# A change to a kernel

A Trainium2 kernel in Tile. Each change is traced through the code before it is run; then its result is given, and at the end why.

## The inputs

The reference program's inputs, by name, type and shape:

~~~text
L0_attn_x: float32 [8, 512, 128]
L0_attn_time_maa_x: float32 [1, 1, 128]
L0_attn_time_maa: float32 [4, 1, 1, 128]
L0_attn_time_maa_w1: float32 [128, 128]
L0_attn_time_maa_w2: float32 [4, 128, 32]
L0_attn_time_decay: float32 [1, 1, 128]
L0_attn_time_decay_w1: float32 [64, 128]
L0_attn_time_decay_w2: float32 [128, 64]
L0_attn_time_aaaaa: float32 [1, 1, 128]
L0_attn_time_aaa_w1: float32 [16, 128]
L0_attn_time_aaa_w2: float32 [128, 16]
L0_attn_time_kkk_w1: float32 [16, 128]
L0_attn_time_kkk_w2: float32 [128, 16]
L0_attn_gate_w1: float32 [128, 128]
L0_attn_gate_w2: float32 [128, 128]
L0_attn_time_misc_a: float32 [1, 1, 128]
L0_attn_ma_w1: float32 [16, 128]
L0_attn_ma_w2: float32 [128, 16]
L0_attn_time_misc_k: float32 [1, 1, 128]
L0_attn_mk_w1: float32 [16, 128]
L0_attn_mk_w2: float32 [128, 16]
L0_attn_receptance: float32 [128, 128]
L0_attn_key_w: float32 [128, 128]
L0_attn_value: float32 [128, 128]
L0_attn_output: float32 [128, 128]
L0_attn_ln_w: float32 [128]
L0_attn_ln_b: float32 [128]
L0_attn_time_faaaa: float32 [128]
L0_ffn_Wr: float32 [48, 128]
L0_ffn_W1: float32 [48, 4, 128, 128]
L0_ffn_b1: float32 [48, 4, 128]
L0_ffn_W2: float32 [48, 4, 128, 32]
L0_ffn_b2: float32 [48, 4, 32]
L1_attn_Wq: float32 [256, 128]
L1_attn_Wk: float32 [256, 128]
L1_attn_Wv: float32 [128, 128]
L1_attn_Wo: float32 [128, 128]
L1_ffn_Wg: float32 [128, 8]
L1_ffn_W1: float32 [8, 128, 512]
L1_ffn_b1: float32 [8, 512]
L1_ffn_W2: float32 [8, 512, 128]
L1_ffn_b2: float32 [8, 128]
L2_attn_qkv_w: float32 [128, 384]
L2_attn_qkv_b: float32 [384]
L2_attn_out_w: float32 [128, 128]
L2_attn_out_b: float32 [128]
L2_attn_g_attn: float32 [128]
L2_attn_b_attn: float32 [128]
L2_attn_g1: float32 [128]
L2_attn_b1: float32 [128]
L2_attn_g2: float32 [128]
L2_attn_b2: float32 [128]
L2_attn_w_ctx: float32 [128, 128]
L2_attn_w_x: float32 [128, 128]
L2_attn_b_inl: float32 [128]
L2_attn_ff_w1: float32 [128, 512]
L2_attn_ff_b1: float32 [512]
L2_attn_ff_w2: float32 [512, 128]
L2_attn_ff_b2: float32 [128]
L2_ffn_w1_w: float32 [512, 128]
L2_ffn_w1_s: float32 [512]
L2_ffn_w2_w: float32 [512, 128]
L2_ffn_w2_s: float32 [512]
L2_ffn_h1_w: float32 [512, 512]
L2_ffn_h1_s: float32 [512]
L2_ffn_h2_w: float32 [512, 512]
L2_ffn_h2_s: float32 [512]
L2_ffn_w3_w: float32 [128, 512]
L2_ffn_w3_s: float32 [128]
L3_attn_W_in: float32 [128, 812]
L3_attn_W_out: float32 [256, 128]
L3_attn_dt_bias: float32 [4]
L3_attn_B_bias: float32 [4, 128]
L3_attn_C_bias: float32 [4, 128]
L3_attn_B_norm_w: float32 [128]
L3_attn_C_norm_w: float32 [128]
L3_attn_D: float32 [4]
L3_ffn_Wq: float32 [128, 128]
L3_ffn_Wk: float32 [128, 128]
L3_ffn_Wv: float32 [128, 128]
L3_ffn_Wo: float32 [128, 128]
L3_ffn_Wff: float32 [128, 128]
~~~

## The kernel

This version passes the check below. Parts that the changes do not touch are left out, as marked.

~~~python
from contextlib import ExitStack, contextmanager
from itertools import chain
import numpy as np
import concourse.bass as bass
import concourse.tile as tile
from concourse import mybir
from concourse.masks import make_identity
F32 = mybir.dt.float32
BF16 = mybir.dt.bfloat16
I32 = mybir.dt.int32
U32 = mybir.dt.uint32
AF = mybir.ActivationFunctionType
ALU = mybir.AluOpType
AX = mybir.AxisListType
PSUM = bass.MemoryType.PSUM
DRAM = bass.MemoryType.DRAM
P = 128
B = 8
T = 512
C = 128
N = B * T
NT = N // P
JT = T // P
H = 16
LAG = 2
# ... lines 26 to 31 left out
        self.parts, self.at, self.n = [], {}, 0
    def add(self, name, a, row=0):
        assert a.ndim == 2 and row + a.shape[0] <= P
        self.parts.append((a, row, self.n))
        self.at[name] = (row, a.shape[0], self.n, a.shape[1])
# ... lines 37 to 44 left out
        self.t, self.at = tile_, at
# ... lines 46 to 52 left out
def bc(ap, axis, n):
    a = ap.unsqueeze(axis)
    shape = list(a.shape)
    shape[axis] = n
    return a.to_broadcast(shape)
class Kern:
    def __init__(self, ctx, tc):
        self.ctx, self.tc, self.nc = ctx, tc, tc.nc
        nc = self.nc
        self.pers = ctx.enter_context(tc.tile_pool(name="pers", bufs=1))
        self.ps = None
        self.dram = ctx.enter_context(tc.tile_pool(name="dram", bufs=1, space=DRAM))
        self.ident = self.pers.tile([P, P], F32, name="ident")
# ... lines 66 to 70 left out
    def banks(self, name, **bufs):
        with self.tc.tile_pool(name=name, bufs=1, space=PSUM) as pool:
            old, self.ps = self.ps, (pool, bufs)
            yield
            self.ps = old
    def psum(self, tag, shape):
        pool, bufs = self.ps
        return pool.tile(list(shape), F32, tag=tag, name=tag, bufs=bufs[tag])
    def pa(self, shape=(P, 512)):
        return self.psum("pa", shape)
    def pf(self, shape=(P, 512)):
        return self.psum("pf", shape)
    def pu(self, n):
        return self.psum("pu", (P, n, 512))
    def evac(self, out, in_):
        self.n_evac += 1
        if self.n_evac % 2:
            self.nc.scalar.copy(out, in_)
        else:
            self.nc.vector.tensor_copy(out, in_)
# ... lines 91 to 98 left out
    def layernorm(self, pool, x, xn, eps, nt=NT, group=8):
        nc = self.nc
        s1 = pool.tile([P, nt], F32, name="ln_s1")
        ss = pool.tile([P, nt], F32, name="ln_ss")
        for g in range(0, nt, group):
            sl = slice(g, g + group)
            nc.vector.tensor_reduce(s1[:, sl], x[:, sl, :], AX.X, ALU.add)
            nc.vector.tensor_scalar(s1[:, sl], s1[:, sl], 1.0 / C, None, ALU.mult)
            nc.vector.tensor_tensor(xn[:, sl, :], x[:, sl, :], bc(s1[:, sl], 2, C), ALU.subtract)
            sq = pool.tile([P, group, C], F32, name="ln_sq")
            nc.scalar.activation(sq, xn[:, sl, :], AF.Square)
            nc.vector.tensor_reduce(ss[:, sl], sq, AX.X, ALU.add)
        std = pool.tile([P, nt], F32, name="ln_std")
        nc.scalar.activation(std, ss, AF.Sqrt, bias=eps, scale=1.0 / C)
        nc.vector.reciprocal(std, std)
        for g in range(0, nt, group):
            sl = slice(g, g + group)
            nc.vector.tensor_tensor(xn[:, sl, :], xn[:, sl, :], bc(std[:, sl], 2, C), ALU.mult)
    def to_features(self, src, dst, nt=NT, scale=None, bias=None):
        nc = self.nc
        for g in range(0, nt, 4):
            ps = self.psum("pa" if "pa" in self.ps[1] else "pf", (P, 4, P))
            for i in range(4):
                nc.tensor.transpose(ps[:, i, :], src[:, g + i, :], self.ident)
            out = dst[:, g * P : (g + 4) * P]
            flat = ps.rearrange("p a b -> p (a b)")
            if scale is not None:
                nc.vector.tensor_scalar(out, flat, scale, bias, ALU.mult, ALU.add)
            else:
                self.evac(out, flat)
# ... lines 129 to 151 left out
    def score(self, kT, qT, g, i0, n_heads, c0, m, q0, pu, stop=True):
# ... lines 153 to 157 left out
    def weigh(self, po, va, at_, i0, n_heads, q0, first, last):
        m = T - q0
        for i in range(n_heads):
            o = slice((i0 + i) * 32, (i0 + i) * 32 + 32)
            self.nc.tensor.matmul(
                po[o, q0:], va[:, i, :], at_[:, i, 0:m], start=first, stop=last
            )
    def normalize(self, pool, out, po, count=None, more=None):
        nc = self.nc
        oT = pool.tile([P, T], F32, name="oT_n")
        self.evac(oT, po)
        ps = self.pf((P, JT, P))
# ... lines 170 to 185 left out
        bufs = [pool.tile([P, JT, H, 32], F32, name=f"{name}{i}") for i in range(2)]
# ... lines 187 to 191 left out
    def project(self, pool, src, w, out, bias=None):
        nc = self.nc
        sT = pool.tile([P, JT * P], F32, name="proj_t")
        self.to_features(src, sT, nt=JT)
        ps = self.pf((P, JT, C))
# ... lines 197 to 221 left out
    one = np.zeros((P, 1), np.float32)
    one[96] = 1.0
# ... lines 224 to 234 left out
    one = np.zeros((64, 1), np.float32)
    one[48] = 1.0
# ... lines 237 to 256 left out
def layer0(k, x, A, at):
# ... lines 258 to 261 left out
    with ExitStack() as ctx:
# ... lines 263 to 266 left out
        xT = cp.tile([P, B, T + 1], F32, name="xT0")
# ... lines 268 to 371 left out
        with tc.tile_pool(name="l0a", bufs=2) as tp, tc.tile_pool(name="l0a1", bufs=1) as tp1:
            xn = tp1.tile([P, NT, C], F32, name="xn0")
# ... lines 374 to 429 left out
        ep = pool("l0e", 2)
        bp = pool("l0b", 1)
        up = pool("l0u", 2)
        def experts(ne=2):
# ... lines 434 to 465 left out
            def output(e):
                py = pys[e] = k.pf((P, 2, P))
# ... lines 468 to 472 left out
                yT = yTs[e] = ep.tile([P, P], F32, name="yT0")
                nc.scalar.activation(yT, py[:, 0, :], AF.Identity, bias=cn["b2"][:, e : e + 1])
            def add(e):
                py = pys.pop(e)
# ... lines 477 to 546 left out
        for jt in range(JT):
# ... lines 548 to 593 left out
            mu = bp.tile([P, P], F32, name="mu")
# ... lines 595 to 615 left out
            for b0 in range(0, B, 4):
                oT = oTs[:, b0 : b0 + 4, :]
# ... lines 618 to 625 left out
    with tc.tile_pool(name="l0z", bufs=2) as zp:
# ... lines 627 to 631 left out
def pack1(i):
# ... lines 633 to 638 left out
    one = np.zeros((4, 2, 16, 2), np.float32)
# ... lines 640 to 652 left out
def choose1(k, cn, xT, idx, gate):
    nc, tc = k.nc, k.tc
    M = E1 * NT
    with tc.tile_pool(name="ch", bufs=1) as pool, tc.tile_pool(name="ch2", bufs=2) as pool2:
        tl = lambda name, shape, dt=F32: pool.tile([P, *shape], dt, name=name)
        ps = k.pa((P, NT, E1))
# ... lines 659 to 698 left out
        ps = k.pa()
# ... lines 700 to 749 left out
            slots = pool2.tile([P, P], F32, name="slots")
# ... lines 751 to 757 left out
class Layer1:
    def __init__(self, k, cp, x, A, at):
# ... lines 760 to 764 left out
        self.xT = cp.tile([P, N], F32, name="xT1")
        self.s = cp.tile([P, NT, C], F32, name="s1")
        self.idx = cp.tile([P, E1, 8], I32, name="idx1")
        self.gate = cp.tile([P, E1, 8], F32, name="gate1")
        self.va2 = [cp.tile([P, JT, H * 9 + 23], F32, name=f"va1{i}") for i in range(2)]
# ... lines 770 to 772 left out
        with tc.tile_pool(name="l1a", bufs=2) as tp, tc.tile_pool(name="l1a1", bufs=1) as tp1:
            xn = tp1.tile([P, NT, C], F32, name="xn1")
# ... lines 775 to 783 left out
        self.qp, self.sp, self.yp = pool("l1q", 2), pool("l1s", LAG + 2), pool("l1y", 2)
# ... lines 785 to 787 left out
    def choice_and_experts(self):
# ... lines 789 to 791 left out
        with k.tc.tile_pool(name="l1w", bufs=2) as wp, k.tc.tile_pool(name="l1e", bufs=2) as ep:
            for e in range(E1):
# ... lines 794 to 814 left out
                for hf in range(2):
                    hT.append(ep.tile([P, 4, 512], F32, name="hT1"))
# ... lines 817 to 824 left out
                for hf in range(2):
                    po = k.pa((P, 4, C))
# ... lines 827 to 843 left out
    def begin(self, b):
        k, nc, cn, qp, xT = self.k, self.k.nc, self.cn, self.qp, self.xT
        q = self.q[b] = {}
        tk = slice(b * T, (b + 1) * T)
        q["qT"] = qp.tile([P, 4, T], F32, name="qT1")
        q["kT"] = qp.tile([P, 2, T], F32, name="kT1")
        for t in range(2):
            ts = slice(t * P, (t + 1) * P)
            ps = k.pa()
            nc.tensor.matmul(ps, cn["Wk"][:, ts], xT[:, tk], start=True, stop=True)
            k.evac(q["kT"][:, t, :], ps)
            yield
            ps = k.pa()
            nc.tensor.matmul(ps, cn["Wq"][:, ts], xT[:, tk], start=True, stop=True)
            for v in range(2):
                own = cn["own"][:, v : v + 1]
                if v:
                    nc.vector.tensor_scalar(q["qT"][:, 2 * t + v, :], ps, own, None, ALU.mult)
                else:
                    nc.scalar.activation(q["qT"][:, 2 * t + v, :], ps, AF.Copy, scale=own)
            yield
        V = qp.tile([P, JT, C], F32, name="V1", bufs=1)
        ps = k.pa((P, JT, C))
        for j in range(JT):
            t0 = (b * JT + j) * P
            nc.tensor.matmul(ps[:, j, :], xT[:, t0 : t0 + P], cn["Wv"], start=True, stop=True)
        nc.vector.tensor_copy(V, ps)
        nc.gpsimd.tensor_copy(
            self.by_head(self.va2[b % 2])[:, :, :, 0:8], V.rearrange("p j (h d) -> p j h d", d=8)
        )
        yield
        ps = k.pa((P, JT, C))
        nc.tensor.matmul(ps, k.half_causal, V, start=True, stop=False)
        for j in range(JT - 1):
            nc.tensor.matmul(
                ps[:, j + 1 :, :], k.half, bc(V[:, j, :], 1, JT - 1 - j), start=False, stop=(j == JT - 2)
            )
        q["hb"] = qp.tile([P, JT, C], F32, name="hb1")
        k.evac(q["hb"], ps)
        q["yb"] = self.yp.tile([P, JT, C], F32, name="yb1")
        yield
# ... lines 885 to 889 left out
        for i, pu in pairs:
# ... lines 891 to 896 left out
        for i, pu in pairs:
# ... lines 898 to 902 left out
    def sums(self, b, g, kc, at_):
        k, nc, q = self.k, self.k.nc, self.q[b]
        va = self.va2[b % 2]
        if kc == 0:
            q["po"] = k.pf()
        po = q["po"]
# ... lines 909 to 914 left out
        if kc == JT - 1:
            q["oT"] = self.yp.tile([P, T], F32, name="oT1")
            k.evac(q["oT"], po)
    def group(self, b, g):
        k, nc, cn, yp, q = self.k, self.k.nc, self.cn, self.yp, self.q[b]
        oT = q["oT"]
        ps = k.pa((P, JT, P))
# ... lines 922 to 924 left out
        of = lambda a: a.rearrange("p t (a i v d) -> p t a i v d", a=2, i=4, v=2)[:, :, g // 2, :, g % 2, :]
# ... lines 926 to 937 left out
        ps = k.pa((P, JT, C))
# ... lines 939 to 942 left out
def layer1(k, x, A, at):
    nc, tc = k.nc, k.tc
    with ExitStack() as ctx:
        ctx.enter_context(k.banks("l1p", pu=2, pf=1, pa=3))
        pool = lambda name, bufs=1: ctx.enter_context(tc.tile_pool(name=name, bufs=bufs))
        L = Layer1(k, pool("l1c"), x, A, at)
        work = ExitStack()
        L.pools(lambda name, bufs: work.enter_context(tc.tile_pool(name=name, bufs=bufs)))
        work.enter_context(tc.manual_schedule(engines={mybir.EngineType.PE}))
        units = [(b, g, kc) for b in range(B) for g in range(4) for kc in range(JT)]
        for _ in L.begin(0):
            pass
        side = L.choice_and_experts()
        held = {}
        front = back = iter(())
        for u in range(len(units) + LAG):
            if u < len(units):
                b, g, kc = units[u]
# ... lines 961 to 965 left out
            if u >= LAG:
                wb, wg, wk = units[u - LAG]
# ... lines 968 to 971 left out
        for _ in chain(back, side):
# ... lines 973 to 981 left out
def pack2(i):
# ... lines 983 to 988 left out
    one = np.zeros((4, 32, 2), np.float32)
    for v in range(2):
        one[:, v * 8 : v * 8 + 8, v] = 1.0
    one = one.reshape(P, 2)
# ... lines 993 to 1019 left out
class BySequence:
    def layernorm(self, x, xn):
        nc = self.k.nc
        s1 = self.sp2.tile([P, JT], F32, name="s1")
        nc.vector.tensor_reduce(s1, x, AX.X, ALU.add)
        nc.vector.tensor_scalar(s1, s1, 1.0 / C, None, ALU.mult)
        nc.vector.tensor_tensor(xn, x, bc(s1, 2, C), ALU.subtract)
        r, v = self.rms(xn, JT, 1e-5)
        nc.vector.tensor_tensor(xn, xn, bc(r, 2, C), ALU.mult)
        return r, v
    def power(self, v):
        r = self.sp2.tile(list(v.shape), F32, name="rs")
        self.k.nc.gpsimd.tensor_tensor(r, v, self.k.minus_half.to_broadcast(list(v.shape)), ALU.pow)
        return r
    def rms(self, x, n, eps, floor=False):
        nc = self.k.nc
        sq = self.tp.tile([P, n, C], F32, name="sq", bufs=1)
        nc.scalar.activation(sq, x, AF.Square)
        ss = self.sp2.tile([P, n], F32, name="ss")
        nc.vector.tensor_reduce(ss, sq, AX.X, ALU.add)
        if floor:
            nc.vector.tensor_scalar(ss, ss, eps * eps, None, ALU.max)
        else:
            nc.vector.tensor_scalar(ss, ss, 1.0 / C, eps, ALU.mult, ALU.add)
        return self.power(ss), ss
class Layer2(BySequence):
    def __init__(self, k, ctx, x, A, at):
# ... lines 1047 to 1061 left out
        self.va2 = [cp.tile([P, JT, H * 9 + 23], F32, name=f"va2{i}") for i in range(2)]
# ... lines 1063 to 1068 left out
        self.sp2 = pool("p", 2)
        self.tp = pool("t", 2)
        self.ep = pool("e", LAG + 2)
# ... lines 1072 to 1075 left out
    def begin(self, b):
        k, nc, cn, tp = self.k, self.k.nc, self.cn, self.tp
        q = self.q[b] = {}
        bt = slice(b * JT, (b + 1) * JT)
        xn = q["xn"] = tp.tile([P, JT, C], F32, name="xn2", bufs=3)
# ... lines 1081 to 1090 left out
        q["xT"] = tp.tile([P, T], F32, name="xT2", bufs=1)
# ... lines 1092 to 1094 left out
        k.to_features(h, xa, nt=JT, scale=cn["g_attn"], bias=cn["b_attn"])
        nc.gpsimd.tensor_tensor(xn, xn, bc(cn["out_b"], 1, JT), ALU.add)
        yield
        q["qT"] = tp.tile([P, 4, T], F32, name="qT2")
        q["kT"] = tp.tile([P, 2, T], F32, name="kT2")
# ... lines 1100 to 1110 left out
                    nc.vector.tensor_scalar(q["qT"][:, g, :], ps, own, bq, ALU.mult, ALU.add)
# ... lines 1112 to 1114 left out
        ps = k.pa((P, JT, C))
# ... lines 1116 to 1123 left out
    def ffn(self, b):
        k, nc, fn, tp = self.k, self.k.nc, self.fn, self.tp
# ... lines 1126 to 1138 left out
        for n in ("h1", "h2"):
            src, hA = hA, hid()
# ... lines 1141 to 1148 left out
        ps = k.pa((P, JT, C))
# ... lines 1150 to 1157 left out
    def strip_scores(self, a, b, g, c0, m, q0, pu, i0, stop=True):
        for n in range(2):
            r = slice((i0 + n) * 32, (i0 + n) * 32 + 32)
            self.k.nc.tensor.matmul(pu[:, n, 0:m], a[r, c0 : c0 + P], b[r, q0 : q0 + m], start=True, stop=stop)
    def maxima(self, b, g, qt):
        k, nc, q = self.k, self.k.nc, self.q[b]
        qT, kT = q["qT"][:, g, :], q["kT"][:, g // 2, :]
        m = (qt + 1) * P
        pairs = [(i, k.pu(2)) for i in (0, 2)]
        for i, pu in pairs:
            self.strip_scores(qT, kT, g, qt * P, m, 0, pu, i, stop=False)
        for i, pu in pairs:
            for w in range(2):
                nc.tensor.matmul(pu[:, w, qt * P : m], k.ident_b, k.neg_b, start=False, stop=True)
        for i, pu in pairs:
            top = self.mpad[g % 2][:, qt, :].rearrange("p (i c) -> p i c", c=32)
            nc.vector.tensor_reduce(top[:, i : i + 2, 16], pu[:, :, 0:m], AX.X, ALU.max)
    def put_maxima(self, b, g):
        k, nc, qT = self.k, self.k.nc, self.q[b]["qT"][:, g, :]
        ps = k.pa((P, JT, P))
        for t in range(JT):
            nc.tensor.transpose(ps[:, t, :], self.mpad[g % 2][:, t, :], k.ident)
        nc.vector.tensor_tensor(qT, qT, ps.rearrange("p a b -> p (a b)"), ALU.add)
    def weights(self, b, g, kc):
        k, nc, q = self.k, self.k.nc, self.q[b]
        m = T - kc * P
        at_ = self.ep.tile([P, 4, T], F32, name="at2")
        pairs = [(i, k.pu(2)) for i in (0, 2)]
        for i, pu in pairs:
            self.strip_scores(q["kT"][:, g // 2, :], q["qT"][:, g, :], g, kc * P, m, kc * P, pu, i)
        for i, pu in pairs:
            nc.scalar.activation(at_[:, i : i + 2, 0:m], pu[:, :, 0:m], AF.Exp, scale=8.0**-0.5)
        k.causal(at_[:, :, 0:P], 4)
        return at_
    def sums(self, b, g, kc, at_):
        k, nc, cn, tp, q = self.k, self.k.nc, self.cn, self.tp, self.q[b]
        va = self.va2[b % 2]
        if kc == 0:
            q["po"] = k.pf()
        po = q["po"]
        heads = [8 * (g // 2) + 2 * i + g % 2 for i in range(4)]
        for i, h in enumerate(heads):
            nc.tensor.matmul(
                po[i * 32 : i * 32 + 32, kc * P :], va[:, kc, h * 9 : h * 9 + 32], at_[:, i, 0 : T - kc * P],
                start=(kc == 0), stop=(kc == JT - 1),
            )
        if kc == JT - 1:
            q["oT"] = tp.tile([P, T], F32, name="oT2")
            k.evac(q["oT"], po)
    def group(self, b, g):
        k, nc, cn, tp, q = self.k, self.k.nc, self.cn, self.tp, self.q[b]
        oT = q["oT"]
        ps = k.pa((P, JT, P))
        for qt in range(JT):
            nc.tensor.transpose(ps[:, qt, :], oT[:, qt * P : (qt + 1) * P], k.ident)
        v = ps.rearrange("p t (h d) -> p t h d", d=32)
        den = self.sp2.tile([P, JT, 4], F32, name="den2")
        nc.vector.reciprocal(den, v[:, :, :, 8])
# ... lines 1216 to 1221 left out
        k.to_features(q["yb"], sT, nt=JT)
        yield
        ps = k.pa((P, JT, C))
        for j in range(JT):
            nc.tensor.matmul(ps[:, j, :], sT[:, j * P : (j + 1) * P], cn["out_w"], start=True, stop=True)
        nc.vector.tensor_tensor(q["xn"], q["xn"], ps, ALU.add)
        ps = k.pa()
        nc.tensor.matmul(ps, cn["out_w"], sT, start=True, stop=True)
        q["ctx"] = tp.tile([P, T], F32, name="ctx2")
        nc.scalar.activation(q["ctx"], ps, AF.Identity, bias=self.out_bc, scale=100.0)
        yield
    def rest(self, b):
        k, nc, cn, tp, q = self.k, self.k.nc, self.cn, self.tp, self.q.pop(b)
        xn = q["xn"]
        h = tp.tile([P, JT, C], F32, name="hr2", bufs=1)
        X = [tp.tile([P, T], F32, name=f"X2_{i}") for i in range(2)]
        self.layernorm(xn, h)
        yield
        yield
        k.to_features(h, X[0], nt=JT, scale=self.g1[:, 0:1], bias=self.g1[:, 1:2])
        yield
        for it in range(ITERS):
            now, then = X[it % 2], X[1 - it % 2]
            ps = k.pa()
            nc.tensor.matmul(ps, cn["w_ctx"], q["ctx"], start=True, stop=False)
            nc.tensor.matmul(ps, cn["w_x"], now, start=False, stop=True)
            u = tp.tile([P, T], F32, name="u2")
            nc.scalar.activation(u, ps, AF.Tanh, bias=cn["b_inl"], scale=0.01)
# ... lines 1250 to 1255 left out
        last, hT = X[ITERS % 2], X[1 - ITERS % 2]
        ps = k.pa((P, JT, P))
        for j in range(JT):
            nc.tensor.transpose(ps[:, j, :], last[:, j * P : (j + 1) * P], k.ident)
        nc.vector.scalar_tensor_tensor(xn, ps, 0.01, xn, ALU.mult, ALU.add)
        self.layernorm(xn, h)
        yield
        yield
        k.to_features(h, hT, nt=JT, scale=cn["g2"], bias=cn["b2"])
        nc.gpsimd.tensor_tensor(xn, xn, bc(cn["ff_b2"], 1, JT), ALU.add)
        yield
        hid = tp.tile([P, 4, T], F32, name="hid2", bufs=3)
        for o in range(4):
            ps = k.pa()
            nc.tensor.matmul(ps, cn["ff_w1"][:, o * P : (o + 1) * P], hT, start=True, stop=True)
            nc.scalar.activation(hid[:, o, :], ps, AF.Gelu, bias=cn["ff_b1"][:, o : o + 1])
        yield
        ps = k.pa((P, JT, C))
# ... lines 1274 to 1279 left out
        nc.vector.tensor_tensor(xn, xn, ps, ALU.add)
        f = q["f"]
        th = tp.tile([P, JT, C], F32, name="th2")
        nc.scalar.activation(th, f, AF.Tanh, scale=0.5)
        nc.vector.scalar_tensor_tensor(th, th, 1.0, f, ALU.add, ALU.mult)
        nc.vector.scalar_tensor_tensor(th, th, 0.5, xn, ALU.mult, ALU.mult)
# ... lines 1286 to 1288 left out
def layer2(k, x, A, at):
    with ExitStack() as ctx:
        ctx.enter_context(k.banks("l2p", pu=2, pf=1, pa=3))
        L = Layer2(k, ctx, x, A, at)
        units = [(b, g, kc) for b in range(B) for g in range(4) for kc in range(JT)]
        held = {}
        ctx.enter_context(k.tc.manual_schedule(engines={mybir.EngineType.PE}))
        for _ in L.begin(0):
            pass
        AHEAD = JT + 1
        for u in range(AHEAD):
            L.maxima(*units[u])
        for _ in L.ffn(0):
            pass
        L.put_maxima(0, 0)
        U = 4 * JT
        front = back = iter(())
        for u in range(len(units) + LAG):
            b, n = divmod(u, U)
            if u < len(units):
                held[u] = L.weights(*units[u])
            next(back, None)
            if n == 1 and b + 1 < B:
                front = chain(L.begin(b + 1), L.ffn(b + 1))
            if u % JT == JT - 1 and u + 1 < len(units):
                L.put_maxima(*units[u + 1][0:2])
            next(front, None)
            if u + AHEAD < len(units):
                L.maxima(*units[u + AHEAD])
            next(back if u % 2 else front, None)
            if u >= LAG:
                wb, g, kc = units[u - LAG]
                L.sums(wb, g, kc, held.pop(u - LAG))
                if kc == JT - 1:
                    back = chain(L.group(wb, g), back)
                    if g == 3:
                        back = chain(back, L.rest(wb))
        for _ in back:
            pass
HM, HP = 4, 64
NA = 32
# ... lines 1330 to 1332 left out
def pack3(i):
# ... lines 1334 to 1336 left out
    p.add("zx", w[:, 0:512])
# ... lines 1338 to 1346 left out
    p.add("kq", rows(np.concatenate([g("B_bias").ravel(), g("C_bias").ravel()])))
    p.add("kqT", np.concatenate([g("B_bias").reshape(HM, C), g("C_bias").reshape(HM, C)]).T)
# ... lines 1349 to 1360 left out
    return (p.at, q.at), {"c3": p.array(), "f3": q.array()}
def softplus(nc, pool, x):
    shape = list(x.shape)
    tl = lambda name: pool.tile(shape, F32, name=name)
# ... lines 1365 to 1370 stand in the diff
    nc.vector.tensor_tensor(q, z, z, ALU.mult)
    nc.vector.tensor_scalar(p, q, 1.0 / 17, None, ALU.mult)
    for n in range(15, 1, -2):
        nc.vector.scalar_tensor_tensor(p, p, 1.0 / n, q, ALU.add, ALU.mult)
    nc.vector.scalar_tensor_tensor(p, p, 1.0, z, ALU.add, ALU.mult)
    nc.vector.tensor_scalar(x, x, 0.0, None, ALU.max)
    nc.vector.scalar_tensor_tensor(x, p, 2.0, x, ALU.mult, ALU.add)
class Layer3:
    def __init__(self, k, ctx, x, A, at, out):
        self.k, self.x, self.out = k, x, out
        nc, tc = k.nc, k.tc
        self.pool = lambda name, bufs=1: ctx.enter_context(tc.tile_pool(name="l3" + name, bufs=bufs))
# ... lines 1383 to 1387 left out
        nc.vector.tensor_scalar(u[:, 0:HM], cn["kqT"][:, HM:], cn["nwT"][:, 0:1], None, ALU.mult)
        nc.vector.tensor_scalar(u[:, HM:], cn["kqT"][:, 0:HM], cn["nwT"][:, 1:2], None, ALU.mult)
        self.wm = cp.tile([P, 2 * HM], F32, name="wm3")
        ps = k.pa()
# ... lines 1392 to 1394 left out
        kq = cn["kq"].rearrange("p (a h n) -> p a h n", a=2, h=HM)
        prod = cp.tile([P, HM, C], F32, name="bb3")
        nc.vector.tensor_tensor(prod, kq[:, 0], kq[:, 1], ALU.mult)
        self.bb = cp.tile([P, HM], F32, name="bbs3")
        nc.vector.tensor_reduce(self.bb, prod, AX.X, ALU.add)
        self.own = cp.tile([P, 4], F32, name="own3")
        nc.vector.tensor_scalar(self.own, self.fn["own"], float(C) ** -0.5, None, ALU.mult)
        self.va2 = [cp.tile([P, JT, C + 24], F32, name=f"va3{i}") for i in range(2)]
        for t in self.va2:
            nc.gpsimd.memset(t, 0.0)
        self.sp2 = self.pool("p", 2)
        self.tp = self.pool("t", 2)
        self.ap = self.pool("a", 1)
# ... lines 1408 to 1443 stand in the diff
        q["kT"] = tp.tile([P, T], F32, name="kT3")
        q["V"] = tp.tile([P, JT, C], F32, name="V3")
# ... lines 1446 to 1451 stand in the diff
            if v % 2:
                nc.vector.tensor_scalar(q["qT"][:, v, :], ps, self.own[:, v : v + 1], None, ALU.mult)
            else:
                nc.scalar.activation(q["qT"][:, v, :], ps, AF.Copy, scale=self.own[:, v : v + 1])
        yield
# ... lines 1457 to 1463 stand in the diff
        yield from self.parameters(q)
    def parameters(self, q):
        k, nc, cn, tp, ap = self.k, self.k.nc, self.cn, self.tp, self.ap
        xT = q["xT"]
        flat = lambda a: a.rearrange("p a b -> p (a b)")
        sm = lambda name, *shape: self.sp2.tile([P, *shape], F32, name=name)
        par = sm("par3", JT, NPAR + 4 + 2 * HM)
        raw = ap.tile([P, JT, 2, C], F32, name="raw3")
        for jt in range(JT):
            o = slice(jt * P, (jt + 1) * P)
            ps = k.pa()
            nc.tensor.matmul(ps[:, 0 : 256 + NPAR], xT[:, o], cn["bcp"], start=True, stop=True)
            c0 = 256 + NPAR
            nc.tensor.matmul(ps[:, c0 + 4 : c0 + 4 + 2 * HM], xT[:, o], self.wm, start=True, stop=True)
# ... lines 1478 to 1495 stand in the diff
        nc.vector.tensor_scalar(a, a, 1e-4, -1.0, ALU.max, ALU.mult)
        v = {n: sm(n + "3", JT, HM) for n in ("adt", "c", "d", "ell", "ein", "eout", "eall", "coef")}
        nc.vector.tensor_tensor(v["adt"], a, dt, ALU.mult)
        nc.vector.tensor_tensor(v["d"], dt, beta[:, 0], ALU.mult)
        nc.vector.tensor_tensor(v["coef"], dt, beta[:, 1], ALU.mult)
        nc.vector.tensor_tensor(v["c"], v["coef"], v["d"], ALU.add)
        yield
        ps = k.pa((P, 3, JT * HM))
        for n, tri in enumerate((k.upto, k.above, k.ones)):
            nc.tensor.matmul(ps[:, n, :], tri, flat(v["adt"]), start=True, stop=True)
# ... lines 1506 to 1513 stand in the diff
        for jt in range(JT):
            for w in range(2):
# ... lines 1516 to 1521 stand in the diff
        nc.vector.tensor_reduce(dot, prod, AX.X, ALU.add)
        meet = par[:, :, NPAR + 4 :].rearrange("p j (a h) -> p j a h", a=2)
        nc.vector.tensor_tensor(meet, meet, bc(rv, 3, HM), ALU.mult)
        kqd = sm("kqd3", JT, HM)
        nc.vector.tensor_tensor(kqd, meet[:, :, 0, :], meet[:, :, 1, :], ALU.add)
        nc.vector.tensor_tensor(kqd, kqd, bc(dot, 2, HM), ALU.add)
# ... lines 1528 to 1533 stand in the diff
        for j in range(JT - 1):
            nc.tensor.matmul(
                ps[:, j + 1 :, :], k.ones, bc(src[:, j, :], 1, JT - 1 - j), start=False, stop=(j == JT - 2)
            )
        theta = ps.rearrange("p a b -> p (a b)")
        n = ap.tile([P, W], F32, name="turns3")
        nc.vector.tensor_scalar(n, theta, 1.0 / (2.0 * np.pi), ROUND, ALU.mult, ALU.add)
# ... lines 1541 to 1546 stand in the diff
        nc.vector.tensor_scalar(t, t, lim, -lim, ALU.min, ALU.max)
        sin, cos = (tp.tile([P, JT, HM, NA], F32, name=nm) for nm in ("sin3", "cos3"))
        of = lambda a: a.rearrange("p j h n -> p (j h n)")
# ... lines 1550 to 1577 stand in the diff
        ps = k.pa((P, HM, P))
        for h in range(HM):
# ... lines 1580 to 1603 stand in the diff
            nc.tensor.matmul(ps[:, h, :], kqT[:, 0, h, :], kqT[:, 1, h, :], start=True, stop=True)
        nc.vector.tensor_tensor(E, E, ps, ALU.mult)
        state = q["state"]
        if jt < JT - 1:
            ph = k.pa((P, HM, HP))
            for h in range(HM):
                nc.tensor.matmul(ph[:, h, :], kq[:, 0, h, :], xe[:, h, :], start=True, stop=True)
            new = tl("state3", HM, HP)
            if state is None:
                nc.vector.tensor_copy(new, ph)
            else:
                nc.vector.tensor_tensor(new, state, bc(v["eall"][:, jt, :], 2, HP), ALU.mult)
                nc.vector.tensor_tensor(new, new, ph, ALU.add)
            q["state"] = new
        yield
# ... lines 1619 to 1629 stand in the diff
        nc.vector.tensor_tensor(yf, yf, z, ALU.mult)
        yield
        ps = k.pa((P, 2, P))
        for w in range(2):
# ... lines 1634 to 1647 stand in the diff
        for i in range(4):
            c0 = (4 * i + g) * 8
            nc.tensor.matmul(
# ... lines 1651 to 1670 stand in the diff
        ps = k.pa((P, JT, C))
        for jt in range(JT):
            for w in range(2):
                nc.tensor.matmul(
                    ps[:, jt, :], q["yT"][:, w, jt, :], cn["W_out"][:, w * C : (w + 1) * C],
                    start=(w == 0), stop=(w == 1),
                )
        nc.scalar.copy(s, ps)
        yield
        z = tp.tile([P, JT, C], F32, name="zo3", bufs=1)
        ps = k.pa((P, JT, C))
        for qt in range(JT):
            for g in range(4):
                nc.tensor.matmul(
                    ps[:, qt, :], q["oT"][:, g, qt * P : (qt + 1) * P], fn["Wo"][:, g * C : (g + 1) * C],
# ... lines 1686 to 1709 stand in the diff
        nc.vector.tensor_tensor(th, th, self.x[:, bt, :], ALU.add)
        nc.sync.dma_start(self.out.rearrange("(j p) c -> p j c", p=P)[:, bt, :], th)
# ... lines 1712 to 1758 stand in the diff
    k.eps_gn = k.eps_tile(0.00064, "eps_gn")
    k.rsqrt2 = k.eps_tile(0.5**0.5, "rsqrt2")
    k.minus_half = k.eps_tile(-0.5, "minus_half")
    k.half = k.pers.tile([P, P], F32, name="half")
    nc.gpsimd.memset(k.half, 0.5)
    k.half_causal = k.pers.tile([P, P], F32, name="half_causal")
    k.causal(k.half_causal, src=k.half)
# ... lines 1766 to 1776 left out
    nc.vector.tensor_copy(k.ident_b, k.ident)
# ... lines 1778 to 1787 left out
    k.causal(k.upto, src=k.ones)
    k.above = k.pers.tile([P, P], F32, name="above")
# ... lines 1790 to 1794 left out
def blocks(tc, out, A, ats):
    with ExitStack() as ctx:
        k = Kern(ctx, tc)
# ... lines 1798 to 1800 left out
        for layer, at in zip(LAYERS, ats):
            layer(k, x, A, at)
def kernel(**inputs):
# ... lines 1804 to 1807 left out
    def give(name, a):
        a = np.ascontiguousarray(a)
        arrays[f"in_{name}_dram"] = a
        A[name] = nc.dram_tensor(
            f"in_{name}_dram", a.shape, mybir.dt.from_np(a.dtype), kind="ExternalInput"
        ).ap()
    give("x", np.asarray(inputs["L0_attn_x"]).reshape(N, C))
    for pack in PACKS:
        at, big = pack(inputs)
        ats.append(at)
# ... lines 1818 to 1823 left out
    return r.results[0]["out_0_dram"].reshape(B, T, C)
~~~

## The check

Each version is built for the chip and then run in the instruction-level simulator with its race detector on. The run must end, and the outputs must be finite and agree with the reference within bounds. A version can fail by a data race, a semaphore race, a deadlock, NaN or inf, wrong values, a read of memory that it has not written, or a refusal by the build. The simulator fills memory that was never written with NaN and refuses most reads of bytes that still belong to an earlier tile. Tile gives a tile its slot at its first write; tiles of one tag take their slots in the order in which the code first writes them, while other ready work may be reordered; a deadlock over slots is found when the kernel is built.

## Change 1, to the kernel above

~~~diff
--- before.py
+++ after.py
@@ -1365,6 +1365,7 @@
     e, z, q, p = tl("sp_e"), tl("sp_z"), tl("sp_q"), tl("sp_p")
     nc.scalar.activation(e, x, AF.Abs)
     nc.scalar.activation(e, e, AF.Exp, scale=-1.0)
+    yield
     nc.vector.tensor_scalar(z, e, 2.0, None, ALU.add)
     nc.vector.reciprocal(z, z)
     nc.vector.tensor_tensor(z, z, e, ALU.mult)
@@ -1408,36 +1409,44 @@
         self.mp = self.pool("m", 2)
         self.ep = self.pool("e", LAG + 2)
         self.q = {}
-    def layernorm(self, x, xn):
-        k, nc = self.k, self.k.nc
-        s1 = self.sp2.tile([P, JT], F32, name="s1")
-        nc.vector.tensor_reduce(s1, x, AX.X, ALU.add)
-        nc.vector.tensor_scalar(s1, s1, 1.0 / C, None, ALU.mult)
-        nc.vector.tensor_tensor(xn, x, bc(s1, 2, C), ALU.subtract)
-        r = self.rms(xn, JT, 1e-5)
-        nc.vector.tensor_tensor(xn, xn, bc(r, 2, C), ALU.mult)
-    def rms(self, x, n, eps, floor=False):
+    def squares(self, x, n, of):
+        sq = self.tp.tile([P, n, C], F32, name="sq" + of, bufs=1)
+        self.k.nc.scalar.activation(sq, x, AF.Square)
+        return sq
+    def root(self, sq, n, eps, of, floor=False):
         nc = self.k.nc
-        sq = self.tp.tile([P, n, C], F32, name="sq", bufs=1)
-        nc.scalar.activation(sq, x, AF.Square)
-        ss = self.sp2.tile([P, n], F32, name="ss")
+        ss = self.sp2.tile([P, n], F32, name="ss" + of)
         nc.vector.tensor_reduce(ss, sq, AX.X, ALU.add)
         if floor:
             nc.vector.tensor_scalar(ss, ss, eps * eps, None, ALU.max)
         else:
             nc.vector.tensor_scalar(ss, ss, 1.0 / C, eps, ALU.mult, ALU.add)
-        r = self.sp2.tile([P, n], F32, name="rs")
+        r = self.sp2.tile([P, n], F32, name="rs" + of)
         nc.gpsimd.tensor_tensor(r, ss, self.k.minus_half.to_broadcast([P, n]), ALU.pow)
         return r
+    def turned(self, src, dst, copy):
+        k = self.k
+        ps = k.pa((P, JT, P))
+        for i in range(JT):
+            k.nc.tensor.transpose(ps[:, i, :], src[:, i, :], k.ident)
+        copy(dst, ps.rearrange("p a b -> p (a b)"))
     def begin(self, b):
         k, nc, cn, fn, tp = self.k, self.k.nc, self.cn, self.fn, self.tp
-        bt = slice(b * JT, (b + 1) * JT)
+        x = self.x[:, b * JT : (b + 1) * JT, :]
         xn = tp.tile([P, JT, C], F32, name="xn3", bufs=1)
-        self.layernorm(self.x[:, bt, :], xn)
+        s1 = self.sp2.tile([P, JT], F32, name="s1")
+        nc.vector.tensor_reduce(s1, x, AX.X, ALU.add)
+        nc.vector.tensor_scalar(s1, s1, 1.0 / C, None, ALU.mult)
+        nc.vector.tensor_tensor(xn, x, bc(s1, 2, C), ALU.subtract)
+        sq = self.squares(xn, JT, "_b")
+        yield
+        r = self.root(sq, JT, 1e-5, "_b")
+        yield
+        nc.vector.tensor_tensor(xn, xn, bc(r, 2, C), ALU.mult)
         yield
         xT = tp.tile([P, T + 1], F32, name="xT3")
         nc.gpsimd.memset(xT[:, T:], 0.0)
-        k.to_features(xn, xT, nt=JT)
+        self.turned(xn, xT[:, 0:T], nc.scalar.copy)
         yield
         q = self.q[b] = {"xT": xT}
         q["qT"] = tp.tile([P, 4, T], F32, name="qT3")
@@ -1446,6 +1455,7 @@
         ps = k.pa()
         nc.tensor.matmul(ps, fn["Wk"], xT[:, 0:T], start=True, stop=True)
         nc.scalar.copy(q["kT"], ps)
+        yield
         ps = k.pa()
         nc.tensor.matmul(ps, fn["Wq"], xT[:, 0:T], start=True, stop=True)
         for v in range(4):
@@ -1457,7 +1467,7 @@
         ps = k.pa((P, JT, C))
         for jt in range(JT):
             nc.tensor.matmul(ps[:, jt, :], xT[:, jt * P : (jt + 1) * P], fn["Wv"], start=True, stop=True)
-        k.evac(q["V"], ps)
+        nc.scalar.copy(q["V"], ps)
         q["oT"] = tp.tile([P, 4, T], F32, name="oT3", bufs=1)
         q["held"], q["po"] = {}, {}
         yield
@@ -1478,18 +1488,21 @@
             nc.tensor.matmul(ps[:, c0 : c0 + 4], xT[:, jt * P + 1 : (jt + 1) * P + 1], cn["trap"], start=True, stop=True)
             nc.scalar.copy(raw[:, jt].rearrange("p a n -> p (a n)"), ps[:, 0:256])
             nc.vector.tensor_copy(par[:, jt, :], ps[:, 256 : c0 + 4 + 2 * HM])
-            if jt % 2:
-                yield
+            yield
         beta = sm("beta3", 2, JT, HM)
         nc.scalar.activation(beta[:, 0], par[:, :, 8:12], AF.Tanh, scale=0.5)
         nc.scalar.activation(beta[:, 1], par[:, :, NPAR : NPAR + 4], AF.Tanh, scale=0.5)
-        nc.vector.tensor_scalar(beta[:, 0], beta[:, 0], 0.5, 0.5, ALU.mult, ALU.add)
-        nc.vector.tensor_scalar(beta[:, 1], beta[:, 1], -0.5, 0.5, ALU.mult, ALU.add)
+        sq = self.squares(raw.rearrange("p j a n -> p (j a) n"), 2 * JT, "_p")
         sp = sm("sp3", 2, JT, HM)
         dt, a = sp[:, 0], sp[:, 1]
         nc.vector.tensor_tensor(dt, par[:, :, 0:4], bc(cn["dt_bias"], 1, JT), ALU.add)
         nc.vector.tensor_copy(a, par[:, :, 4:8])
-        softplus(nc, self.sp2, sp.rearrange("p a b c -> p (a b c)"))
+        grow = softplus(nc, self.sp2, sp.rearrange("p a b c -> p (a b c)"))
+        next(grow)
+        yield
+        next(grow, None)
+        nc.vector.tensor_scalar(beta[:, 0], beta[:, 0], 0.5, 0.5, ALU.mult, ALU.add)
+        nc.vector.tensor_scalar(beta[:, 1], beta[:, 1], -0.5, 0.5, ALU.mult, ALU.add)
         ad = ap.tile([P, JT, HM, NA], F32, name="ad3")
         nc.vector.tensor_tensor(ad, bc(par[:, :, 12:44], 2, HM), bc(dt, 3, NA), ALU.mult)
         src = ad.rearrange("p j h n -> p j (h n)")
@@ -1506,8 +1519,9 @@
         for n, name in enumerate(("ein", "eout", "eall")):
             nc.scalar.activation(flat(v[name]), ps[:, n, :], AF.Exp)
         nc.vector.tensor_scalar(flat(v["ell"]), ps[:, 0, :], -1.0, None, ALU.mult)
+        r = self.root(sq, 2 * JT, 1e-5, "_p")
+        yield
         nc.vector.tensor_tensor(v["eout"], v["eout"], v["c"], ALU.mult)
-        r = self.rms(raw.rearrange("p j a n -> p (j a) n"), 2 * JT, 1e-5)
         rv = r.rearrange("p (j a) -> p j a", a=2)
         BC = tp.tile([P, JT, 2, C], F32, name="BC3")
         nw = cn["nw"].rearrange("p (a n) -> p a n", n=C)
@@ -1516,6 +1530,7 @@
                 nc.vector.scalar_tensor_tensor(
                     BC[:, jt, w, :], raw[:, jt, w, :], rv[:, jt, w : w + 1], nw[:, w, :], ALU.mult, ALU.mult
                 )
+        yield
         prod = ap.tile([P, JT, C], F32, name="prod3")
         nc.vector.tensor_tensor(prod, BC[:, :, 0, :], BC[:, :, 1, :], ALU.mult)
         dot = sm("dot3", JT)
@@ -1528,6 +1543,7 @@
         nc.vector.tensor_tensor(kqd, kqd, bc(self.bb, 1, JT), ALU.add)
         nc.vector.tensor_tensor(v["coef"], v["coef"], kqd, ALU.mult)
         nc.vector.tensor_tensor(v["coef"], bc(cn["D"], 1, JT), v["coef"], ALU.subtract)
+        yield
         W = JT * HM * NA
         ps = k.pa((P, JT, HM * NA))
         nc.tensor.matmul(ps, k.upto, src, start=True, stop=False)
@@ -1541,6 +1557,7 @@
         nc.vector.tensor_scalar(n, n, -ROUND, None, ALU.add)
         t = ap.tile([P, W], F32, name="angle3")
         nc.vector.scalar_tensor_tensor(t, n, -TWO_PI[0], theta, ALU.mult, ALU.add)
+        yield
         for part in TWO_PI[1:]:
             nc.vector.scalar_tensor_tensor(t, n, -part, t, ALU.mult, ALU.add)
         lim = 3.1415925
@@ -1550,28 +1567,33 @@
         nc.scalar.activation(of(sin), t, AF.Sin)
         nc.scalar.activation(n, t, AF.Sin, scale=0.5)
         nc.scalar.activation(n, n, AF.Square)
+        yield
         nc.vector.tensor_scalar(of(cos), n, -2.0, 1.0, ALU.mult, ALU.add)
         q.update(v=v, BC=BC, sin=sin, cos=cos, state=None)
-        q["yT"] = tp.tile([P, 2, JT, P], F32, name="yT3", bufs=1)
+        q["yT"] = tp.tile([P, 2, JT, P], F32, name="yT3")
     def mixer(self, b, jt):
         k, nc, cn, mp, q = self.k, self.k.nc, self.cn, self.mp, self.q[b]
         v, xT = q["v"], q["xT"]
         tl = lambda name, *shape: mp.tile([P, *shape], F32, name=name)
+        one = lambda name, *shape: mp.tile([P, *shape], F32, name=name, bufs=1)
         ps = k.pa()
         nc.tensor.matmul(ps, xT[:, jt * P : (jt + 1) * P], cn["zx"], start=True, stop=True)
         z = tl("z3", 256)
         nc.scalar.activation(z, ps[:, 0:256], AF.Tanh, scale=0.5)
-        nc.vector.scalar_tensor_tensor(z, z, 1.0, ps[:, 0:256], ALU.add, ALU.mult)
-        xv = tl("xv3", HM, HP)
-        nc.scalar.copy(xv.rearrange("p h d -> p (h d)"), ps[:, 256:512])
-        kq = tl("kq3", 2, HM, C)
+        zx = tl("zx3", 512)
+        nc.scalar.copy(zx, ps)
+        xv = zx[:, 256:].rearrange("p (h d) -> p h d", d=HP)
+        kq = one("kq3", 2, HM, C)
         bias = cn["kq"].rearrange("p (a h n) -> p a h n", a=2, h=HM)
         nc.gpsimd.tensor_tensor(kq, bc(q["BC"][:, jt], 2, HM), bias, ALU.add)
+        yield
+        nc.vector.scalar_tensor_tensor(z, z, 1.0, zx[:, 0:256], ALU.add, ALU.mult)
         sn, cs = (bc(q[n][:, jt], 1, 2) for n in ("sin", "cos"))
         x1, x2 = kq[:, :, :, 0:NA], kq[:, :, :, NA : 2 * NA]
-        t = [tl(f"rope{i}", 2, HM, NA) for i in range(4)]
+        t = [one(f"rope{i}", 2, HM, NA) for i in range(4)]
         for i, (a, r) in enumerate(((x1, cs), (x2, sn), (x1, sn), (x2, cs))):
             nc.vector.tensor_tensor(t[i], a, r, ALU.mult)
+        yield
         nc.vector.tensor_tensor(x1, t[0], t[1], ALU.subtract)
         nc.vector.tensor_tensor(x2, t[2], t[3], ALU.add)
         yield
@@ -1580,24 +1602,24 @@
             nc.tensor.matmul(
                 ps[:, h, :], v["adt"][:, jt, h : h + 1].to_broadcast([P, P]), k.upto, start=True, stop=True
             )
-        E = tl("E3", HM, P)
+        E = one("E3", HM, P)
         for h in range(HM):
             nc.scalar.activation(E[:, h, :], ps[:, h, :], AF.Exp, bias=v["ell"][:, jt, h : h + 1])
         k.causal(E, HM)
-        xc = tl("xc3", HM, HP)
+        xc = one("xc3", HM, HP)
         nc.gpsimd.tensor_tensor(xc, xv, bc(v["c"][:, jt, :], 2, HP), ALU.mult)
         y = tl("y3", HM, HP)
         nc.gpsimd.tensor_tensor(y, xv, bc(v["coef"][:, jt, :], 2, HP), ALU.mult)
         if jt < JT - 1:
-            xe = tl("xe3", HM, HP)
+            xe = one("xe3", HM, HP)
             nc.gpsimd.tensor_tensor(xe, xv, bc(v["eout"][:, jt, :], 2, HP), ALU.mult)
         yield
-        kqT = tl("kqT3", 2, HM, C)
+        kqT = one("kqT3", 2, HM, C)
         for w in range(2):
             ps = k.pa((P, HM, P))
             for h in range(HM):
                 nc.tensor.transpose(ps[:, h, :], kq[:, w, h, :], k.ident)
-            k.evac(kqT[:, w], ps)
+            (nc.vector.tensor_copy if w else nc.scalar.copy)(kqT[:, w], ps)
             yield
         ps = k.pa((P, HM, P))
         for h in range(HM):
@@ -1619,11 +1641,12 @@
         py = k.pa((P, 2, HM, HP))
         for h in range(HM):
             nc.tensor.matmul(py[:, 0, h, :], E[:, h, :], xc[:, h, :], start=True, stop=True)
-        nc.vector.tensor_tensor(y, y, py[:, 0], ALU.add)
         if state is not None:
             for h in range(HM):
                 nc.tensor.matmul(py[:, 1, h, :], kqT[:, 1, h, :], state[:, h, :], start=True, stop=True)
-            inter = tl("inter3", HM, HP)
+        nc.vector.tensor_tensor(y, y, py[:, 0], ALU.add)
+        if state is not None:
+            inter = one("inter3", HM, HP)
             nc.vector.tensor_tensor(inter, py[:, 1], bc(v["ein"][:, jt, :], 2, HP), ALU.mult)
             nc.vector.tensor_tensor(y, y, inter, ALU.add)
         yf = y.rearrange("p h d -> p (h d)")
@@ -1634,14 +1657,37 @@
             nc.tensor.transpose(ps[:, w, :], yf[:, w * P : (w + 1) * P], k.ident)
         nc.scalar.copy(q["yT"][:, :, jt, :], ps)
         yield
+    def scores(self, b, u):
+        k, nc, q = self.k, self.k.nc, self.q[b]
+        g, kc = divmod(u, JT)
+        E = self.ep.tile([P, 4, T], F32, name="at3")
+        sm, nm = (self.ep.tile([P, 4], F32, name=n) for n in ("sm3", "nm3"))
+        q["held"][u] = E, sm
+        pus = [k.pu(2) for _ in range(2)]
+        for n in range(4):
+            r = slice(n * 32, n * 32 + 32)
+            nc.tensor.matmul(
+                pus[n // 2][:, n % 2, :], q["kT"][r, kc * P : (kc + 1) * P], q["qT"][r, g, :], start=True, stop=True
+            )
+        for i, pu in enumerate(pus):
+            nc.vector.tensor_reduce(nm[:, 2 * i : 2 * i + 2], pu, AX.X, ALU.max, negate=True)
+            for n in (2 * i, 2 * i + 1):
+                w = slice(n, n + 1)
+                nc.scalar.activation(E[:, n, :], pu[:, n % 2, :], AF.Exp, bias=nm[:, w], accum_out=sm[:, w])
+            yield
+    def scale(self, b, u):
+        k, nc, q = self.k, self.k.nc, self.q[b]
+        g, kc = divmod(u, JT)
+        va = self.va2[b % 2]
+        _, sm = q["held"][u]
+        heads = lambda a: a.rearrange("p (i v d) -> p i v d", v=4, d=8)[:, :, g, :]
+        nc.vector.reciprocal(sm, sm)
+        nc.gpsimd.tensor_tensor(heads(va[:, kc, 0:C]), heads(q["V"][:, kc, :]), bc(sm, 2, 8), ALU.mult)
     def weigh(self, b, u):
         k, nc, q = self.k, self.k.nc, self.q[b]
         g, kc = divmod(u, JT)
         va = self.va2[b % 2]
-        E, sm = q["held"].pop(u)
-        heads = lambda a: a.rearrange("p (i v d) -> p i v d", v=4, d=8)[:, :, g, :]
-        nc.vector.reciprocal(sm, sm)
-        nc.gpsimd.tensor_tensor(heads(va[:, kc, 0:C]), heads(q["V"][:, kc, :]), bc(sm, 2, 8), ALU.mult)
+        E, _ = q["held"].pop(u)
         if kc == 0:
             q["po"][g] = k.pf()
         po = q["po"][g]
@@ -1651,20 +1697,7 @@
                 po[i * 32 : i * 32 + 32, :], va[:, kc, c0 : c0 + 32], E[:, i, :], start=(kc == 0), stop=(kc == JT - 1)
             )
         if kc == JT - 1:
-            k.evac(q["oT"][:, g, :], q["po"].pop(g))
-    def scores(self, b, u):
-        k, nc, q = self.k, self.k.nc, self.q[b]
-        g, kc = divmod(u, JT)
-        E, sm, nm = (self.ep.tile([P, 4, n] if n > 1 else [P, 4], F32, name=nm) for n, nm in ((T, "at3"), (1, "sm3"), (1, "nm3")))
-        q["held"][u] = E, sm
-        pus = [k.psum("pu", (P, T)) for _ in range(4)]
-        for n, pu in enumerate(pus):
-            r = slice(n * 32, n * 32 + 32)
-            nc.tensor.matmul(pu, q["kT"][r, kc * P : (kc + 1) * P], q["qT"][r, g, :], start=True, stop=True)
-        for n, pu in enumerate(pus):
-            w = slice(n, n + 1)
-            nc.vector.tensor_reduce(nm[:, w], pu, AX.X, ALU.max, negate=True)
-            nc.scalar.activation(E[:, n, :], pu, AF.Exp, bias=nm[:, w], accum_out=sm[:, w])
+            nc.scalar.copy(q["oT"][:, g, :], q["po"].pop(g))
     def end(self, b):
         k, nc, cn, fn, tp, q = self.k, self.k.nc, self.cn, self.fn, self.tp, self.q.pop(b)
         s = tp.tile([P, JT, C], F32, name="s3", bufs=1)
@@ -1686,24 +1719,30 @@
                     start=(g == 0), stop=(g == 3),
                 )
         nc.scalar.copy(z, ps)
-        yield
-        r = self.rms(z, JT, 1e-12, floor=True)
+        sq = self.squares(z, JT, "_e")
+        yield
+        r = self.root(sq, JT, 1e-12, "_e", floor=True)
+        yield
         nc.vector.tensor_tensor(z, z, bc(r, 2, C), ALU.mult)
         yield
-        yield
         zT = tp.tile([P, T], F32, name="zT3", bufs=1)
-        k.to_features(z, zT, nt=JT)
+        self.turned(z, zT, nc.vector.tensor_copy)
         yield
         f = tp.tile([P, JT, C], F32, name="f3", bufs=1)
         ps = k.pa((P, JT, C))
         for jt in range(JT):
             nc.tensor.matmul(ps[:, jt, :], zT[:, jt * P : (jt + 1) * P], fn["Wff"], start=True, stop=True)
         nc.scalar.copy(f, ps)
-        r = self.rms(f, JT, 1e-12, floor=True)
+        sq = self.squares(f, JT, "_e")
+        yield
+        r = self.root(sq, JT, 1e-12, "_e", floor=True)
+        yield
         nc.vector.tensor_tensor(f, f, bc(r, 2, C), ALU.mult)
+        yield
         nc.scalar.activation(f, f, AF.Gelu)
         th = tp.tile([P, JT, C], F32, name="th3", bufs=1)
         nc.scalar.activation(th, f, AF.Tanh, scale=0.5)
+        yield
         nc.vector.scalar_tensor_tensor(th, th, 1.0, f, ALU.add, ALU.mult)
         nc.vector.scalar_tensor_tensor(th, th, 0.25, s, ALU.mult, ALU.mult)
         bt = slice(b * JT, (b + 1) * JT)
@@ -1712,47 +1751,45 @@
         yield
 def layer3(k, x, A, at):
     with ExitStack() as ctx:
-        ctx.enter_context(k.banks("l3p", pu=4, pf=1, pa=3))
+        ctx.enter_context(k.banks("l3p", pu=2, pf=1, pa=3))
         L = Layer3(k, ctx, x, A, at, k.out)
-        ctx.enter_context(k.tc.manual_schedule(engines={mybir.EngineType.PE}))
+        E = mybir.EngineType
+        ctx.enter_context(k.tc.manual_schedule(engines={E.PE, E.DVE, E.Activation, E.Pool}))
         for _ in L.begin(0):
             pass
         U = 4 * JT
-        AHEAD = 300
         HEAD = 4
-        running = [L.mixer(0, 0)]
+        mixers, starts, ends = [L.mixer(0, 0)], [], []
+        def step(works):
+            for w in list(works):
+                if next(w, False) is False:
+                    works.remove(w)
         for n in range(B * U + LAG):
             b, u = divmod(n, U)
-            steps = iter(running)
-            def step(share):
-                for _ in range(share):
-                    w = next(steps, None)
-                    if w is not None and next(w, False) is False:
-                        running.remove(w)
+            scores = iter(())
             if b < B:
                 if u == 0 and b + 1 < B:
-                    running.append(L.begin(b + 1))
+                    starts.append(L.begin(b + 1))
                 mb, mu = divmod(n + HEAD, U)
                 if mb < B and mu % 4 == 0 and (mb, mu) != (0, 0):
-                    running.append(L.mixer(mb, mu // 4))
-                steps = iter(list(running))
-                half = (len(running) + 1) // 2
-                with k.tc.high_priority(offset=AHEAD):
-                    L.scores(b, u)
-                step(half)
-            else:
-                half = 0
+                    mixers.append(L.mixer(mb, mu // 4))
+                scores = L.scores(b, u)
+            next(scores, None)
+            step(mixers)
+            step(starts)
+            next(scores, None)
             if n >= LAG:
-                wb, wu = divmod(n - LAG, U)
-                with k.tc.high_priority(offset=AHEAD):
-                    L.weigh(wb, wu)
-                if wu == U - 1:
-                    running.insert(0, L.end(wb))
-            step(len(running))
-        while running:
-            for w in list(running):
-                if next(w, False) is False:
-                    running.remove(w)
+                L.weigh(*divmod(n - LAG, U))
+                if (n - LAG) % U == U - 1:
+                    ends.append(L.end((n - LAG) // U))
+            if 1 <= n <= B * U:
+                L.scale(*divmod(n - 1, U))
+            step(mixers)
+            step(starts)
+            step(ends)
+        while mixers or ends:
+            step(mixers)
+            step(ends)
 def setup(k):
     nc = k.nc
     k.eps5 = k.eps_tile(1e-5, "eps5")
~~~

### Trace

1. The diff, hunk by hunk.
- `softplus` gains a `yield` and becomes a generator.
- `layernorm` and `rms` become `squares`, `root` and `turned`, with tags `sq_b`, `sq_p`, `sq_e` (bufs=1, pool `tp`), `ss*`, `rs*`. `begin` inlines the norm.
- `begin` gains a `yield` after `kT`. `V` is evacuated on ScalarE.
- `parameters` yields after every `jt`, takes the squares early, calls `root` later and gains four more yields. `yT3` goes from one slot to two.
- `mixer` gains `zx3` (512 fp32, two slots) and two yields. `kq3`, `rope*`, `E3`, `xc3`, `xe3`, `kqT3`, `inter3` drop to one slot. Both `py` matmul groups precede the reads.
- `scores` becomes a generator on two `k.pu(2)` tiles. `scale` is split from `weigh`.
- `end` gains yields and uses `sq_e`.
- `layer3`: `pu=2`, manual order on PE, DVE, ACT and Pool, and a new loop with lists `mixers`, `starts`, `ends`.

2. `softplus`. `next(grow)` issues Abs and Exp. `next(grow, None)` runs the rest to its end before `ad` reads `dt`. The `beta` affine moves down but still precedes `v["d"]` and `v["coef"]`. No other caller is printed.

3. PSUM. Each `pu` tile is (P, 2, 512) fp32, two banks. The sum is 2×2 + 1 + 3 = 8 banks. In `scores`, row strip `n` writes `pus[n // 2][:, n % 2, :]`, so n = 0..3 land in four different banks. The Trainium skill, page "PSUM — Partial Sum Buffer", forbids different row tiles in one bank at once; one bank per strip satisfies it. The reduce of `pu` gives (P, 2), matching `nm[:, 2i:2i+2]`. `scores` has two yields and the loop calls `next(scores, None)` twice, so both halves are issued and both `pu` tiles are read within the trip.

4. Are `pa` tiles held across a yield? In `begin`, the Wk tile is copied before the new yield. In `mixer`, `ps` is read by the Tanh and by `nc.scalar.copy(zx, ps)` before the yield, and the later op reads `zx[:, 0:256]`. In `parameters`, `theta` is last read by `scalar_tensor_tensor(t, n, -TWO_PI[0], theta, ...)`, directly before the yield. None crosses.

5. `scale` against `weigh`, LAG = 2. Trip n runs `weigh(n-2)`, then `scale(n-1)`. At n = 1, `scale(0,0)`; at n = 2, `weigh(0,0)`, then `scale(0,1)`. At n = 128, `scale(7,15)`; at n = 129, `weigh(7,15)`. `held[u]` is read by `scale` one trip before `weigh` pops it. `scale(u+1)` writes `va[:, kc]` of the next `kc`, so `weigh(u)` sees the same columns as before. At trip 16b+17, `weigh(b,15)` runs before `end(b)` pops `q`, and `scale` is then on b+1. `ep` has 4 slots for 3 live units.

6. Length of `begin`. Its own yields: squares, root, multiply, `turned`, `kT`, `qT`, `V`, which is 7. `parameters`: 4 (`jt`), softplus, after `v["c"]`, after `root`, after `BC`, after `coef`, after the angle, after Square, which is 11. The total is 18, so step 19 runs `q.update(v=v, ...)` and allocates `yT`. `begin(b+1)` joins at u = 0 and gets two steps a trip: trip u holds steps 2u+1 and 2u+2, and step 19 is at u = 9. `mixer(b+1, 0)` joins when (n+4) mod 16 = 0, at u = 12. `q["v"]` exists by then.

7. Length of `mixer`. Yields: after `kq`, after the rope products, after the rope sums, after `xe`, two for `kqT`, after `state`, after `yf * z`, after the `yT` copy: 9. A mixer that joins at trip n does steps 1 to 8 in trips n..n+3 and step 9 in trip n+4, ahead of its successor in the list. Step 9 reads only `y`, a two-slot tag. So do the one-slot tags overlap between mixers? Not in the steady state: `kq` is last read in step 7, `E`, `xc`, `kqT`, `inter` in step 8.

8. The start differs. `mixers` begins as `[L.mixer(0, 0)]`, not yet stepped. At n = 0, `divmod(0 + 4, 16)` gives (0, 4), `mu % 4 == 0` holds and the pair is not (0, 0), so `L.mixer(0, 1)` is appended in the same trip. The two advance together, step for step. `state` survives this, since step 7 of mixer 0 sets `q["state"]` before step 7 of mixer 1 reads it. The earlier loop had the same pairing with two slots per tag, which fitted two mixers.

9. One slot with two mixers. Trip 0, first `step(mixers)`:
- mixer 0 writes `kq` A with `nc.gpsimd.tensor_tensor(kq, ...)` into the only `kq3` slot;
- mixer 1 writes `kq` B on Pool, which needs A released.
A is released after its last readers: the transposes of steps 5 and 6 and the `ph` matmuls of step 7.
Second `step(mixers)`: mixer 0 writes `rope0..3`; mixer 1 then issues `tensor_tensor(t[i], a, r, ALU.mult)` on DVE, reading B and needing the `rope` slots. Those slots are freed by `tensor_tensor(x1, t[0], t[1], ALU.subtract)` and its partner, step 3 of mixer 0, which the code writes in trip 1, later on DVE.

10. Does reordering break this? Before the change only PE was in `manual_schedule`. Now `engines={E.PE, E.DVE, E.Activation, E.Pool}` keeps the written order on all four. The Trainium skill, page "TensorE: Matmul & The Clock Gate", states that ACT and DVE queues are strict FIFO. The cycle on DVE alone: mixer 1's rope product waits for the `rope0` slot, the slot waits for mixer 0's subtract, and the subtract stands behind the product. A second cycle runs through Pool: the write of B waits for the `ph` matmuls, which read `xe`, and `xe` of mixer 0 is written on Pool in step 4, behind the write of B. PE order gives a third: mixer 1's transposes in step 5 read B and precede mixer 0's transposes in step 6, which must finish to free A. This last one holds even if only PE kept its order.

11. Remaining places. `end(b)` joins at u = 1 of b+1, one step a trip, 10 yields. Its first step reads `yT`, finished by `mixer(b,3)` at u = 12. `oT3` (bufs=1) of b+1 is first written at u = 5, after `end(b)` reads its own in step 2, at u = 2. `sq_p` is released by `root` inside the same `begin`. SBUF: `sq_b` and `sq_e` add 2 KiB each, `yT3` 4 KiB, `zx3` 4 KiB less 2 KiB for `xv3`, in all 10 KiB. The one-slot tags return 4+4+4+2+1+1+1 = 17 KiB (`kq3`, four `rope`, `kqT3`, `E3`, `xc3`, `xe3`, `inter3`). The use shrinks. GpSimd operands stay in SBUF: `xv` is a view of `zx`.

12. Weighing. The banks, the space, the values and the steady-state slot order close. The fault of steps 8 to 10 is fixed by the written order at n = 0 and holds on every schedule: mixers (0,0) and (0,1) both need the single `kq3` and `rope` slots, with the releasing instructions queued behind the waiting ones. The forecast is a deadlock over slots, found when the kernel is built, before any value is computed.

Verdict before the run: it deadlocks (chance of passing: 4 in 100).

### Result

The version deadlocked.

~~~text
DeadlockException: Deadlock detected!
Tile kq3_17998 (needed by I-17999, InstTensorTensor from kernel.py::1588) is waiting for a slot of tag 'kq3' (without tag= or offset=, a tile's tag is its name) of pool 'l3m' (bufs=1); all of that tag's slots are held by kq3_17990.
If the tiles on a line above must be live at the same time, raise bufs= for their tag or give some of them another tag.
  line 1858, in kernel: with tile.TileContext(nc) as tc:
~~~

## Trying a fix

Steps 8 to 10 found it: kq3_17998 is mixer (0,1)'s `kq`, and kq3_17990, mixer (0,0)'s, holds the one slot of tag 'kq3' in pool 'l3m'. Mixer (0,0) must pass step 7 first; draining it before the loop restores the spacing and keeps every one-slot tag.

~~~diff
--- before.py
+++ after.py
@@ -1760,5 +1760,7 @@
         U = 4 * JT
         HEAD = 4
-        mixers, starts, ends = [L.mixer(0, 0)], [], []
+        mixers, starts, ends = [], [], []
+        for _ in L.mixer(0, 0):
+            pass
         def step(works):
             for w in list(works):
~~~

Mixer (0,0) now ends before (0,1) starts, with `q["v"]` and `state` set in time. Later mixers join four trips apart and make eight steps by then; step 9 touches no one-slot tag. Written order then satisfies `pa`, `pu`, `pf`, `ep` with 3 of 4 slots, and the one-slot tiles of `begin` and `end`. No tile is added. The remaining risk is a fault that the build's stop hid, which the recounted order makes unlikely. Chance of passing: 88 in 100.

The patched version passed the check.

The run confirms that one-slot `kq3` and `rope` tags suffice once mixer (0, 0) finishes before the loop; the patched version was not run on a chip. It cures the fault for the check and gives up only the overlap of that mixer with the first trips. That the two tiles belong to mixers (0, 0) and (0, 1) is inferred; the message names none. Single hunks were not run alone.

## Why change 1 failed

The rule comes from the message: a tile waits until its tag has a free slot. The wait becomes a deadlock where the last use of every tile that holds one of the tag's slots itself waits, for instance through data, an engine's kept order or the order of a tag's first writes, for the waiting write or for work behind it.

Before the change, `tl` gave each of these tags the two slots of `self.pool("m", 2)`, which protected the two mixers that start together.

On a chip. The build stops while the instructions are being ordered, so no program exists and nothing reaches a chip.

On a chip. The build stops while the instructions are being ordered, so no program exists and nothing reaches a chip.

The trace in hindsight. One count in step 1 is false: besides the yield after every `jt`, `parameters` gains six yields, not four (after `next(grow)`, `root`, `BC`, `coef`, the angle and Square); step 6 counts them correctly. Step 12 says "on every schedule", which no run tested. Step 8 decided it by running n = 0 and finding two mixers in lockstep; step 9 named `kq3`.

Step 10 took for granted that `manual_schedule` keeps written order, which the code shown does not define; the deadlock agrees with it. Its `rope` cycle is not in the message, and its PE-only claim was not run. Step 2 rested on left-out lines for other `softplus` callers. The patched version keeps the rest of the change and passes, so this check found no fault in what steps 2 to 7 and 11 cleared.

To carry over. When a tag loses slots in generators that a loop interleaves, step the first trips by hand as well as the steady state. Check that the last use of each tile does not wait for the write that needs its slot, or for work behind that write.
